# A change to a kernel

A Trainium2 kernel in raw Bass. Each change is traced through the code before it is run; then its result is given, and at the end why.

## The inputs

From the reference program:

~~~python
kernel_name = 'mk_seq_preln_d2_jaxref_r8_9b059a'
~~~

The reference program's inputs, by name, type and shape:

~~~text
L0_attn_x: bfloat16 [1, 2048, 256]
L0_attn_W_qkv: bfloat16 [256, 768]
L0_attn_b_qkv: bfloat16 [768]
L0_attn_W_out: bfloat16 [256, 256]
L0_attn_b_out: bfloat16 [256]
L0_ffn_router_w: float32 [2048, 256]
L0_ffn_router_b: float32 [2048]
L0_ffn_expert_w: float32 [8, 256, 256]
L0_ffn_expert_b: float32 [8, 256]
L1_attn_d_kv_w: float32 [64, 256]
L1_attn_d_kv_b: float32 [64]
L1_attn_u_k_w: float32 [2048, 64]
L1_attn_u_k_b: float32 [2048]
L1_attn_u_v_w: float32 [2048, 64]
L1_attn_u_v_b: float32 [2048]
L1_attn_d_q_w: float32 [64, 256]
L1_attn_d_q_b: float32 [64]
L1_attn_u_q_w: float32 [2048, 64]
L1_attn_u_q_b: float32 [2048]
L1_attn_qr_w: float32 [1024, 64]
L1_attn_qr_b: float32 [1024]
L1_attn_out_w: float32 [256, 2048]
L1_attn_out_b: float32 [256]
L1_ffn_SU_ug: float32 [256]
L1_ffn_SU_dp: float32 [1024]
L1_ffn_Wscale_ug: float32 [2048]
L1_ffn_Wscale_dp: float32 [256]
L1_ffn_W_up: float32 [1024, 256]
L1_ffn_W_gate: float32 [1024, 256]
L1_ffn_W_down: float32 [256, 1024]
~~~

## The kernel

This version passes the check below. Parts that the changes do not touch are left out, as marked.

~~~python
from contextlib import ExitStack
import concourse.bass as bass
from concourse import mybir
F32 = mybir.dt.float32
BF16 = mybir.dt.bfloat16
ACT = mybir.ActivationFunctionType
ALU = mybir.AluOpType
AX_X = mybir.AxisListType.X
P = 128
BANK = 512
EPS = 1e-5
MASKED = -1e30
class Signal:
    def __init__(self, sem):
        self.sem, self.n, self.trip, self.per = sem, 0, None, 0
    def by(self, ins, step=1):
        ins.then_inc(self.sem, step)
        self.n += step
        return self.n
    def lift(self, eng):
        eng.sem_inc(self.sem, 1)
        self.n += 1
    def wait(self, eng, n=None):
        n = self.n if n is None else n
        eng.wait_ge(self.sem, n if self.trip is None else self.trip * self.per + n)
    def enter(self, trip, per):
        self.trip, self.per, self.start = trip, per, self.n
    def leave(self, trips):
        assert self.n - self.start == self.per, (self.n - self.start, self.per)
        self.n, self.trip = self.start + trips * self.per, None
def decoder_two_layers(nc, x_in, wqk, bqk, wv, bv, wout, bout, rwT, rb, ewT, eb,
                       dlatT, blat, uq, uk, bq, uv, buv, qr1T, qr2T, br1, br2, outwT, outb,
                       su_ug, su_dp, ws_ug, ws_dp, wupT, wgateT, wdownT,
                       c_ident, c_mask, c_had, c_cos, c_sin, out):
    T, D = x_in.shape[1], x_in.shape[2]
    NT, KD, NB = T // P, D // P, T // BANK
    NH = wqk.shape[1]
    HD = 16
    E, O = 8, D
    C = 64
    DH = 128
    INTER = wupT.shape[1]
    NI = INTER // P
    pe, dve, act, pool, sp = nc.tensor, nc.vector, nc.scalar, nc.gpsimd, nc.sync
    top = ExitStack()
    def sb(ctx, name, shape, dt=F32):
        return ctx.enter_context(nc.sbuf_tensor(name, shape, dt))
    def signal(name):
        return Signal(top.enter_context(nc.semaphore(name)))
    with top:
        psS = top.enter_context(nc.psum_tensor("psS", [P, 4 * BANK], F32))
        psT = [top.enter_context(nc.psum_tensor(f"psT{i}", [P, BANK], F32)) for i in range(2)]
        psO = top.enter_context(nc.psum_tensor("psO", [P, BANK], F32))
        psP = top.enter_context(nc.psum_tensor("psP", [P, BANK], F32))
        psTb = [t[:, :].bitcast(BF16) for t in psT]
        s_load0, s_load1, s_load2, s_load3 = (signal(f"s_load{i}") for i in range(4))
        s_store = signal("s_store")
        s_dve = signal("s_dve")
        s_actc = signal("s_actc")
        s_pool = signal("s_pool")
# ... lines 61 to 63 left out
        s_mm = signal("s_mm")
        s_ev = signal("s_ev")
        s_eva = signal("s_eva")
        s_sc = signal("s_sc")
        s_nm = signal("s_nm")
        s_exp = signal("s_exp")
        s_tr = signal("s_tr")
        s_te = signal("s_te")
        s_tea = signal("s_tea")
        s_pv = signal("s_pv")
        s_on = signal("s_on")
# ... lines 75 to 80 left out
        for sig in (s_sc, s_tr, s_pv):
            sig.lift(pe)
        for sig in (s_nm, s_on, s_te):
            sig.lift(dve)
        for sig in (s_exp, s_tea):
            sig.lift(act)
        s_pool.lift(pool)
        def link(ins):
            s_dve.by(ins)
            s_dve.wait(dve)
        def load(sig, dst, src, eng=None):
            sig.by((eng or sp).dma_start(dst, src), 16)
        def broadcast(src):
            return src.partition_broadcast(P)
        ident = sb(top, "ident", [P, P])
        identb = sb(top, "identb", [P, P], BF16)
        x1 = sb(top, "x1", [P, NT, D], BF16)
        x2 = sb(top, "x2", [P, NT, D])
# ... lines 99 to 101 left out
        load(s_load0, ident[:, :], c_ident)
        def layernorm(x, h):
            for t in range(NT):
                ins = dve.bn_stats(stats[:, t, :], x[:, t, :])
            link(ins)
            for t in range(NT):
                ins = dve.bn_aggr(mv[:, t, :], stats[:, t, :])
            link(ins)
            s_ln.by(dve.tensor_scalar(rstd[:, :], mv[:, :, 1], EPS, None, ALU.add))
            s_ln.wait(act)
            s_sq.by(act.activation(rstd[:, :], rstd[:, :], ACT.Sqrt))
            s_sq.wait(dve)
            link(dve.reciprocal(rstd[:, :], rstd[:, :]))
            for t in range(NT):
                s_h.by(dve.tensor_scalar(h[:, t, :], x[:, t, :], mv[:, t, 0:1], rstd[:, t:t + 1],
                                         ALU.subtract, ALU.mult))
        def to_features(h, hT, idn, dt):
            per = 4 if dt == F32 else 8
            first = s_h.n - NT
            jobs = [(t, k) for k in range(KD) for t in range(NT)]
            freed = [(s_ev, s_ev.n), (s_eva, s_eva.n)]
            for g in range(len(jobs) // per):
                bank = psT[g % 2][:, :] if dt == F32 else psTb[g % 2]
                freed[g % 2][0].wait(pe, freed[g % 2][1])
                for n, (t, k) in enumerate(jobs[g * per:(g + 1) * per]):
                    s_h.wait(pe, first + t + 1)
                    ins = pe.transpose(bank[:, n * P:(n + 1) * P], h[:, t, k * P:(k + 1) * P], idn)
                s_mm.by(ins)
                t0, k0 = jobs[g * per]
                dst = hT[:, k0, t0 * P:(t0 + per) * P]
                if g % 2:
                    s_mm.wait(act)
                    freed[1] = (s_eva, s_eva.by(act.copy(dst, bank[:, 0:per * P])))
                else:
                    s_mm.wait(dve)
                    freed[0] = (s_ev, s_ev.by(dve.tensor_copy(dst, bank[:, 0:per * P])))
            s_eva.wait(pe)
            s_ev.wait(pe)
        def attend(tiles, per, idn, score, P2, PT, value, width, store):
# ... lines 141 to 160 left out
            def exps(n, banks):
                b = n % 2
                i, keys = tiles[n]
                start = s_exp.n
                s_nm.wait(act)
                if n >= 2:
                    s_tr.wait(act, normed[n - 2][0])
                    s_on.wait(act, normed[n - 2][1])
                else:
                    s_tr.wait(act, self_tr[0])
                for j in range(banks):
                    w = min(BANK, keys - j * BANK)
                    s_exp.by(act.activation(P2[:, b, j * BANK:j * BANK + w], psS[:, j * BANK:j * BANK + w], ACT.Exp,
                                            bias=nmax[:, b:b + 1], scale=1.0, accum_out=den[:, b, j:j + 1]))
                scored[n] = (start, s_exp.n)
            def back(n, middle):
                i, keys = tiles[n]
                b = n % 2
                blocks = keys // P
                groups = [(g, min(per, blocks - g)) for g in range(0, blocks, per)]
                copied = []
                for q, (g0, cnt) in enumerate(groups):
                    s_exp.wait(pe, scored[n][1] if q == 0 else scored[n][0] + 1)
                    bank_free[q % 2][0].wait(pe, bank_free[q % 2][1])
                    bank = psT[q % 2][:, :] if per == 4 else psTb[q % 2]
                    for m in range(cnt):
                        ins = pe.transpose(bank[:, m * P:(m + 1) * P], P2[:, b, (g0 + m) * P:(g0 + m + 1) * P], idn)
                    s_tr.by(ins)
                    dst = PT[:, q, 0:cnt * P]
                    use_act = q in (0, 3) if len(groups) > 1 else True
                    if q == 1:
                        middle()
                    eng = act if use_act else dve
                    s_tr.wait(eng)
                    s_pv.wait(eng, pv_done[0])
                    src = bank[:, 0:cnt * P]
                    if use_act:
                        bank_free[q % 2] = (s_tea, s_tea.by(act.copy(dst, src)))
                    else:
                        bank_free[q % 2] = (s_te, s_te.by(dve.tensor_copy(dst, src)))
                    copied.append(bank_free[q % 2])
                    if q >= 1:
                        sums(n, q - 1, groups, copied)
                if len(groups) == 1:
                    middle()
                sums(n, len(groups) - 1, groups, copied)
                banks = -(-keys // BANK)
                s_exp.wait(dve, scored[n][1])
                link(dve.reduce_sum(rden[:, b:b + 1], den[:, b, 0:banks], AX_X))
                link(dve.reciprocal(rden[:, b:b + 1], rden[:, b:b + 1]))
                s_pv.wait(dve)
                s_on.by(dve.tensor_scalar(store(i), psO[:, b * width:(b + 1) * width], rden[:, b:b + 1], None, ALU.mult))
                normed[n] = (s_tr.n, s_on.n)
                pv_done[0] = s_pv.n
            def sums(n, q, groups, copied):
                g0, cnt = groups[q]
                b = n % 2
                copied[q][0].wait(pe, copied[q][1])
                if q == 0:
                    s_on.wait(pe, on_before[0])
                for m in range(cnt):
                    ins = pe.matmul(psO[:, b * width:(b + 1) * width], PT[:, q, m * P:(m + 1) * P], value(g0 + m),
                                    start=(g0 + m == 0), stop=(g0 + m == groups[-1][0] + groups[-1][1] - 1))
                if q == len(groups) - 1:
                    s_pv.by(ins)
                    on_before[0] = s_on.n + 1
# ... lines 227 to 238 left out
        pmax = sb(top, "pmax", [P, 4])
        nmax = sb(top, "nmax", [P, 2])
        den = sb(top, "den", [P, 2, 4])
        rden = sb(top, "rden", [P, 2])
        with ExitStack() as L:
# ... lines 244 to 259 left out
            PT = sb(L, "PT0", [P, 2, 8 * P], BF16)
# ... lines 261 to 321 left out
                def score(i, j, w):
                    last = (j + 1) * BANK >= (i + 1) * P
                    ins = pe.matmul(psS[:, j * BANK:j * BANK + w], qT[:, i * P:(i + 1) * P],
                                    kT[:, j * BANK:j * BANK + w], start=True, stop=not last)
                    if last:
                        ins = pe.matmul(psS[:, i * P:(i + 1) * P], identb[:, :], maskb[:, :], start=False, stop=True)
                    return ins
# ... lines 329 to 355 left out
        with ExitStack() as L:
            hB = sb(L, "hB", [P, NT, D], BF16)
            hBT = sb(L, "hBT", [P, KD, T], BF16)
            EO = E * O
# ... lines 360 to 373 left out
            def split3(dst, src):
                for s in range(3):
                    link(dve.tensor_copy(dst[s], src))
                    if s < 2:
                        link(dve.tensor_tensor(src, src, dst[s], ALU.subtract))
# ... lines 379 to 389 left out
            def products(bank, t, parts, q, cols):
                for s in range(3):
                    for k in range(KD):
                        pe.matmul(bank, hBT[:, k, t * P:(t + 1) * P], parts[s][:, k, cols],
                                  start=(s == 0 and k == 0), stop=False)
                for s in range(3):
                    ins = pe.matmul(bank, onesb[:, :], b3[s][:, q, cols], start=False, stop=(s == 2))
                return ins
            def logits(t):
                s_lc.wait(pe)
                for j in range(4):
                    s_lg.by(products(psS[:, j * BANK:(j + 1) * BANK], t, rw3, 0, slice(j * BANK, (j + 1) * BANK)))
            def experts(t):
                s_mix.wait(pe)
                for j, bank in enumerate((psT[0], psT[1], psO, psP)):
                    s_ex.by(products(bank[:, :], t, ew3, 1, slice(j * BANK, (j + 1) * BANK)))
            logits(0)
            for t in range(NT):
# ... lines 408 to 425 left out
                s_gap.by(dve.tensor_tensor(gap[:, :], hi4[:, 3, :], lo4[:, 3, :], ALU.subtract))
                s_gap.wait(act)
                act.activation(w12[:, 0, :], gap[:, :], ACT.Sigmoid)
                s_sig.by(act.activation(w12[:, 1, :], gap[:, :], ACT.Sigmoid, scale=-1.0))
# ... lines 430 to 448 left out
        with ExitStack() as L:
            ctx1 = sb(L, "ctx1", [P, NT, NH * C])
            BT = sb(L, "BT", [P, NH // 2, D])
            M = ExitStack()
            latT = sb(M, "latT", [P, T])
            kvtok = sb(M, "kvtok", [P, NT, C])
            blat_s = sb(M, "blat_s", [P, 1])
            with ExitStack() as N:
# ... lines 457 to 459 left out
                outb_s = sb(N, "outb_s", [P, D])
                bout1 = sb(N, "bout1", [P, D])
                hC = sb(N, "hC", [P, NT, D])
                hCT = sb(N, "hCT", [P, KD, T])
# ... lines 464 to 472 left out
                layernorm(x2, hC)
# ... lines 474 to 480 left out
                s_ev.by(dve.tensor_scalar(latT[:, :], psS[:, :], blat_s[:, 0:1], None, ALU.add))
                s_ev.wait(pe)
                for g in range(NT // 4):
                    s_ev.wait(pe)
                    for m in range(4):
                        ins = pe.transpose(psT[0][:, m * P:(m + 1) * P], latT[:, (4 * g + m) * P:(4 * g + m + 1) * P], ident[:, :])
                    s_mm.by(ins)
                    s_mm.wait(dve)
                    s_ev.by(dve.tensor_copy(kvtok[:, 4 * g:4 * g + 4, :],
                                            psT[0][:, :].rearrange("p (m c) -> p m c", c=P)[:, :, C:2 * C]))
                for h in range(NH):
# ... lines 492 to 494 left out
                    s_ev.by(dve.tensor_copy(BT[(h % 2) * C:(h % 2 + 1) * C, h // 2, :], psO[0:C, 0:D]))
# ... lines 496 to 500 left out
                link(dve.tensor_tensor(bout1[:, :], psP[:, 0:D], outb_s[:, :], ALU.add))
                for t in range(NT):
                    ins = dve.tensor_tensor(x2[:, t, :], x2[:, t, :], bout1[:, :], ALU.add)
                link(ins)
                nc.all_engine_barrier()
            uq_a = sb(M, "uq_a", [P, NH, C])
            uk_a = sb(M, "uk_a", [P, NH, C])
            bq_a = sb(M, "bq_a", [P, NH])
            qr1_a = sb(M, "qr1_a", [P, NH, C])
            qr2_a = sb(M, "qr2_a", [P, NH, C])
            br1_a = sb(M, "br1_a", [P, NH])
            br2_a = sb(M, "br2_a", [P, NH])
            cos_s = sb(M, "cos_s", [P, T])
            sin_s = sb(M, "sin_s", [P, T])
            beta = sb(M, "beta", [C, NH])
            uq_h = sb(M, "uq_h", [P, C])
            uk_h = sb(M, "uk_h", [P, C])
            wr1 = sb(M, "wr1", [P, P])
            wr2 = sb(M, "wr2", [P, P])
            fold = sb(M, "fold", [C, C])
            t1 = sb(M, "t1", [P, BANK])
            t2 = sb(M, "t2", [P, BANK])
            qT = sb(M, "qT1", [P, T])
            kT = sb(M, "kT1", [P, T])
            P2 = sb(M, "P21", [P, 2, T])
            PT = sb(M, "PT1", [P, 4, 4 * P])
            load(s_load3, uq_a[:, :, :], uq.rearrange("(h p) n -> p h n", p=P))
            load(s_load3, uk_a[:, :, :], uk.rearrange("(h p) n -> p h n", p=P))
            load(s_load3, bq_a[:, :], bq)
            for half in range(2):
                rows = slice(half * C, (half + 1) * C)
                load(s_load3, qr1_a[rows, :, :], qr1T)
                load(s_load3, qr2_a[rows, :, :], qr2T)
                load(s_load3, br1_a[rows, :], br1)
                load(s_load3, br2_a[rows, :], br2)
            load(s_load3, cos_s[:, :], c_cos)
            load(s_load3, sin_s[:, :], c_sin)
            pool.memset(wr1[:, :], 0.0)
            s_pool.by(pool.memset(wr2[:, :], 0.0))
            s_pool.wait(pool)
            s_load3.wait(pe)
            s_load3.wait(dve)
            s_load3.wait(pool)
            for h in range(NH):
                ins = pe.matmul(psP[0:C, h:h + 1], uk_a[:, h, :], bq_a[:, h:h + 1], start=True, stop=True)
            s_mm.by(ins)
            s_mm.wait(dve)
            dve.tensor_copy(beta[:, :], psP[0:C, 0:NH])
            s_ev.by(dve.tensor_copy(kT[0:C, :], latT[C:2 * C, :]))
            s_ev.wait(dve)
            s_ev.wait(pe)
            SCALE = float(DH + C) ** -0.5
            tiles = [(i, T) for i in range(NT)]
            per_trip = {
                s_sc: NT * NB, s_exp: NT * NB, s_nm: NT, s_pv: NT, s_on: NT, s_dve: 3 * NT,
                s_tr: NT * NB, s_te: NT * NB // 2, s_tea: NT * NB // 2, s_mm: 1 + 3 * NB, s_ev: 1 + 4 * NB, s_pool: 6 + NB,
            }
            with nc.Fori(0, NH) as h:
                for sig, per in per_trip.items():
                    sig.enter(h, per)
                s_mm.wait(pool)
                s_pool.wait(pool)
                one = bass.ds(h, 1)
                flat = lambda a: a.rearrange("p a n -> p (a n)")
                s_pool.by(pool.tensor_copy(uq_h[:, :], flat(uq_a[:, one, :])))
                s_pool.by(pool.tensor_copy(uk_h[:, :], flat(uk_a[:, one, :])))
                for w, src in ((wr1, qr1_a), (wr2, qr2_a)):
                    for half in range(2):
                        rows = slice(half * C, (half + 1) * C)
                        s_pool.wait(pool)
                        s_pool.by(pool.tensor_copy(w[rows, rows], flat(src[rows, one, :])))
                s_pool.wait(pe)
                s_on.wait(pe)
                s_mm.by(pe.matmul(psO[0:C, 0:C], uq_h[:, :], uk_h[:, :], start=True, stop=True))
                s_mm.wait(dve)
                s_ev.by(dve.tensor_copy(fold[:, :], psO[0:C, 0:C]))
                s_ev.wait(pe)
                s_sc.wait(dve)
                folded = s_ev.n
                for j in range(NB):
                    cols = slice(j * BANK, (j + 1) * BANK)
                    s_ev.wait(pe)
                    s_mm.by(pe.matmul(psT[0][:, :], wr1[:, :], latT[:, cols], start=True, stop=True))
                    s_mm.by(pe.matmul(psT[1][:, :], wr2[:, :], latT[:, cols], start=True, stop=True))
                    s_mm.by(pe.matmul(psP[0:C, :], fold[:, :], latT[0:C, cols], start=True, stop=True))
                    s_mm.wait(dve, s_mm.n - 2)
                    s_pool.wait(dve)
                    s_ev.by(dve.scalar_tensor_tensor(out=t1[:, :], in0=psT[0][:, :], scalar=br1_a[:, one],
                                                     in1=cos_s[:, cols], op0=ALU.add, op1=ALU.mult))
                    s_mm.wait(dve, s_mm.n - 1)
                    s_ev.by(dve.scalar_tensor_tensor(out=t2[:, :], in0=psT[1][:, :], scalar=br2_a[:, one],
                                                     in1=sin_s[:, cols], op0=ALU.add, op1=ALU.mult))
                    s_mm.wait(dve)
                    s_ev.by(dve.tensor_scalar(qT[0:C, cols], psP[0:C, :], beta[:, one], SCALE, ALU.add, ALU.mult))
                    s_ev.wait(dve, s_ev.n - 1)
                    s_ev.by(dve.tensor_tensor(qT[C:2 * C, cols], t1[0:C, :], t2[0:C, :], ALU.add))
                    s_ev.wait(pool, s_ev.n - 2)
                    s_pool.wait(pool)
                    if j == 0:
                        s_sc.wait(pool)
                    s_pool.by(pool.tensor_tensor(kT[C:2 * C, cols], t1[C:2 * C, :], t2[C:2 * C, :], ALU.add))
                s_ev.wait(pe)
                s_pool.wait(pe)
                def score(i, j, w):
                    return pe.matmul(psS[:, j * BANK:j * BANK + w], qT[:, i * P:(i + 1) * P],
                                     kT[:, j * BANK:j * BANK + w], start=True, stop=True)
                attend(tiles, 4, ident[:, :], score, P2, PT,
                       lambda m: kvtok[:, m, :], C, lambda i: ctx1[:, i, bass.ds(h * C, C)])
                for sig in per_trip:
                    sig.leave(NH)
            nc.all_engine_barrier()
            M.close()
            with ExitStack() as N:
                cT = sb(N, "cT", [P, NH // 2, P])
                KB = NH // 2
                for t in range(NT):
                    for g in range(KB // 4):
                        s_ev.wait(pe)
                        for m in range(4):
                            ins = pe.transpose(psT[g][:, m * P:(m + 1) * P], ctx1[:, t, (4 * g + m) * P:(4 * g + m + 1) * P], ident[:, :])
                        s_mm.by(ins)
                        s_mm.wait(dve)
                        s_ev.by(dve.tensor_copy(cT[:, 4 * g:4 * g + 4, :], psT[g][:, :].rearrange("p (m c) -> p m c", c=P)))
                    s_ev.wait(pe)
                    for m in range(KB):
                        ins = pe.matmul(psO[:, 0:D], cT[:, m, :], BT[:, m, :], start=(m == 0), stop=(m == KB - 1))
                    s_mm.by(ins)
                    s_mm.wait(dve)
                    s_ev.by(dve.tensor_tensor(x2[:, t, :], x2[:, t, :], psO[:, 0:D], ALU.add))
                s_ev.wait(dve)
                nc.all_engine_barrier()
        with ExitStack() as L:
# ... lines 633 to 656 left out
            s_load4.wait(dve)
            s_load4.wait(act)
            link(dve.tensor_scalar(wsd[:, :], wsd[:, :], float(INTER) ** -0.5, None, ALU.mult))
            def minus(a, b):
                return bin(a & b).count("1") % 2
# ... lines 662 to 716 left out
def kernel(**inputs):
# ... lines 718 to 721 left out
    T, D = a["L0_attn_x"].shape[1:]
    NH, HD, C, DH, E = 16, 16, 64, 128, 8
    lay = {}
# ... lines 725 to 728 left out
    bq, bk = b[0:D].reshape(NH, HD), b[D:2 * D].reshape(NH, HD)
# ... lines 730 to 763 left out
    cos, sin = np.cos(angle), np.sin(angle)
    scale = np.float32((DH + C) ** -0.5)
    cos2, sin2 = np.concatenate([cos, cos]), np.concatenate([-sin, sin])
    lay["cos"] = np.concatenate([cos2 * scale, cos2]).astype(np.float32)
    lay["sin"] = np.concatenate([sin2 * scale, sin2]).astype(np.float32)
    nc = bacc.Bacc("TRN2", target_bir_lowering=False, num_devices=1)
    arrays, args = {}, []
    for name, v in lay.items():
        v = np.ascontiguousarray(v)
        arrays[f"in_{name}"] = v
        args.append(nc.dram_tensor(f"in_{name}", v.shape, mybir.dt.from_np(v.dtype), kind="ExternalInput").ap())
    out = nc.dram_tensor("out_x", (1, T, D), F32, kind="ExternalOutput").ap()
# ... lines 776 to 779 left out
~~~

## The check

Each version is built for the chip and then run in the instruction-level simulator with its race detector on. The run must end, and the outputs must be finite and agree with the reference within bounds. A version can fail by a data race, a semaphore race, a deadlock, NaN or inf, wrong values, a read of memory that it has not written, or a refusal by the build. The simulator fills memory that was never written with NaN and refuses most reads of bytes that still belong to an earlier tile.

## Change 1, to the kernel above

~~~diff
--- before.py
+++ after.py
@@ -3,6 +3,7 @@
 from concourse import mybir
 F32 = mybir.dt.float32
 BF16 = mybir.dt.bfloat16
+F32R = mybir.dt.float32r
 ACT = mybir.ActivationFunctionType
 ALU = mybir.AluOpType
 AX_X = mybir.AxisListType.X
@@ -31,7 +32,7 @@
 def decoder_two_layers(nc, x_in, wqk, bqk, wv, bv, wout, bout, rwT, rb, ewT, eb,
                        dlatT, blat, uq, uk, bq, uv, buv, qr1T, qr2T, br1, br2, outwT, outb,
                        su_ug, su_dp, ws_ug, ws_dp, wupT, wgateT, wdownT,
-                       c_ident, c_mask, c_had, c_cos, c_sin, out):
+                       c_ident, c_mask, c_had, c_trig, out):
     T, D = x_in.shape[1], x_in.shape[2]
     NT, KD, NB = T // P, D // P, T // BANK
     NH = wqk.shape[1]
@@ -94,7 +95,6 @@
             return src.partition_broadcast(P)
         ident = sb(top, "ident", [P, P])
         identb = sb(top, "identb", [P, P], BF16)
-        x1 = sb(top, "x1", [P, NT, D], BF16)
         x2 = sb(top, "x2", [P, NT, D])
         stats = sb(top, "stats", [P, NT, 6])
         mv = sb(top, "mv", [P, NT, 2])
@@ -236,10 +236,12 @@
                     back(n, lambda: exps(n + 1, nb))
                 else:
                     back(n, lambda: None)
+        first_layer = ExitStack()
         pmax = sb(top, "pmax", [P, 4])
         nmax = sb(top, "nmax", [P, 2])
         den = sb(top, "den", [P, 2, 4])
         rden = sb(top, "rden", [P, 2])
+        x1 = sb(first_layer, "x1", [P, NT, D], BF16)
         with ExitStack() as L:
             hA = sb(L, "hA", [P, NT, D], BF16)
             hAT = sb(L, "hAT", [P, KD, T], BF16)
@@ -446,21 +448,32 @@
                 s_mix.by(ins)
             s_mix.wait(dve)
             nc.all_engine_barrier()
+        first_layer.close()
         with ExitStack() as L:
-            ctx1 = sb(L, "ctx1", [P, NT, NH * C])
-            BT = sb(L, "BT", [P, NH // 2, D])
-            M = ExitStack()
-            latT = sb(M, "latT", [P, T])
-            kvtok = sb(M, "kvtok", [P, NT, C])
-            blat_s = sb(M, "blat_s", [P, 1])
+            SLOTS = NH + 1
+            SCALE = float(DH + C) ** -0.5
+            latent, rotary = slice(C, 2 * C), slice(0, C)
+            lat_hi = sb(L, "lat_hi", [P, T], F32R)
+            lat_lo = sb(L, "lat_lo", [P, T], F32R)
+            kv_both = sb(L, "kv_both", [P, NT, 2 * C], F32R)
+            BT = sb(L, "BT", [P, SLOTS, D])
+            fold_hi = sb(L, "fold_hi", [C, SLOTS, C], F32R)
+            fold_lo = sb(L, "fold_lo", [C, SLOTS, C], F32R)
+            beta = sb(L, "beta", [P, SLOTS])
+            qr_hi = [sb(L, f"qr_hi{r}", [P, SLOTS, C], F32R) for r in range(2)]
+            qr_lo = [sb(L, f"qr_lo{r}", [P, SLOTS, C], F32R) for r in range(2)]
+            br = [sb(L, f"br{r}", [P, SLOTS]) for r in range(2)]
+            trig = sb(L, "trig", [P, T])
+            load(s_load3, trig[:, :], c_trig)
+            for r, src in enumerate((br1, br2)):
+                for half in (rotary, latent):
+                    load(s_load3, br[r][half, 0:NH], src)
             with ExitStack() as N:
                 outw_s = sb(N, "outw_s", [P, NH, D])
                 uv_s = sb(N, "uv_s", [P, NH, C])
                 buv_s = sb(N, "buv_s", [P, NH])
                 outb_s = sb(N, "outb_s", [P, D])
-                bout1 = sb(N, "bout1", [P, D])
-                hC = sb(N, "hC", [P, NT, D])
-                hCT = sb(N, "hCT", [P, KD, T])
+                blat_s = sb(N, "blat_s", [P, 1])
                 dlat_s = sb(N, "dlat_s", [P, KD, P])
                 load(s_load2, dlat_s[:, :, :], dlatT.rearrange("(k p) n -> p k n", p=P))
                 load(s_load2, blat_s[:, :], blat)
@@ -470,6 +483,10 @@
                 load(s_load2, outb_s[:, :], broadcast(outb))
                 s_load2.wait(pe)
                 s_load2.wait(dve)
+                hC = sb(N, "hC", [P, NT, D])
+                hCT = sb(N, "hCT", [P, KD, T])
+                latf_s = sb(N, "latf", [P, T])
+                latf = latf_s[:, :]
                 layernorm(x2, hC)
                 to_features(hC, hCT, ident[:, :], F32)
                 for j in range(NB):
@@ -478,157 +495,295 @@
                                         start=(k == 0), stop=(k == KD - 1))
                 s_mm.by(ins)
                 s_mm.wait(dve)
-                s_ev.by(dve.tensor_scalar(latT[:, :], psS[:, :], blat_s[:, 0:1], None, ALU.add))
-                s_ev.wait(pe)
+                link(dve.tensor_scalar(latf, psS[:, :], blat_s[:, 0:1], None, ALU.add))
+                link(dve.tensor_copy(lat_hi[:, :], latf))
+                link(dve.tensor_tensor(lat_lo[:, :], latf, lat_hi[:, :].bitcast(F32), ALU.subtract))
+                s_dve.wait(pe)
                 for g in range(NT // 4):
                     s_ev.wait(pe)
                     for m in range(4):
-                        ins = pe.transpose(psT[0][:, m * P:(m + 1) * P], latT[:, (4 * g + m) * P:(4 * g + m + 1) * P], ident[:, :])
+                        ins = pe.transpose(psT[0][:, m * P:(m + 1) * P], latf[:, (4 * g + m) * P:(4 * g + m + 1) * P], ident[:, :])
                     s_mm.by(ins)
                     s_mm.wait(dve)
-                    s_ev.by(dve.tensor_copy(kvtok[:, 4 * g:4 * g + 4, :],
-                                            psT[0][:, :].rearrange("p (m c) -> p m c", c=P)[:, :, C:2 * C]))
+                    kv = psT[0][:, :].rearrange("p (m c) -> p m c", c=P)[:, :, C:2 * C]
+                    link(dve.tensor_copy(kv_both[:, 4 * g:4 * g + 4, 0:C], kv))
+                    s_ev.by(dve.tensor_tensor(kv_both[:, 4 * g:4 * g + 4, C:2 * C], kv,
+                                              kv_both[:, 4 * g:4 * g + 4, 0:C].bitcast(F32), ALU.subtract))
                 for h in range(NH):
                     s_ev.wait(pe)
                     s_mm.by(pe.matmul(psO[0:C, 0:D], uv_s[:, h, :], outw_s[:, h, :], start=True, stop=True))
                     s_mm.wait(dve)
-                    s_ev.by(dve.tensor_copy(BT[(h % 2) * C:(h % 2 + 1) * C, h // 2, :], psO[0:C, 0:D]))
+                    dve.tensor_copy(BT[0:C, h + 1, :], psO[0:C, 0:D])
+                    s_ev.by(dve.tensor_copy(BT[C:2 * C, h + 1, :], psO[0:C, 0:D]))
+                link(dve.memset(BT[:, 0, :], 0.0))
                 for h in range(NH):
                     ins = pe.matmul(psP[:, 0:D], buv_s[:, h:h + 1].broadcast_to([P, P]), outw_s[:, h, :],
                                     start=(h == 0), stop=(h == NH - 1))
                 s_mm.by(ins)
                 s_mm.wait(dve)
-                link(dve.tensor_tensor(bout1[:, :], psP[:, 0:D], outb_s[:, :], ALU.add))
+                link(dve.tensor_tensor(outb_s[:, :], psP[:, 0:D], outb_s[:, :], ALU.add))
                 for t in range(NT):
-                    ins = dve.tensor_tensor(x2[:, t, :], x2[:, t, :], bout1[:, :], ALU.add)
+                    ins = dve.tensor_tensor(x2[:, t, :], x2[:, t, :], outb_s[:, :], ALU.add)
                 link(ins)
                 nc.all_engine_barrier()
-            uq_a = sb(M, "uq_a", [P, NH, C])
-            uk_a = sb(M, "uk_a", [P, NH, C])
-            bq_a = sb(M, "bq_a", [P, NH])
-            qr1_a = sb(M, "qr1_a", [P, NH, C])
-            qr2_a = sb(M, "qr2_a", [P, NH, C])
-            br1_a = sb(M, "br1_a", [P, NH])
-            br2_a = sb(M, "br2_a", [P, NH])
-            cos_s = sb(M, "cos_s", [P, T])
-            sin_s = sb(M, "sin_s", [P, T])
-            beta = sb(M, "beta", [C, NH])
-            uq_h = sb(M, "uq_h", [P, C])
-            uk_h = sb(M, "uk_h", [P, C])
-            wr1 = sb(M, "wr1", [P, P])
-            wr2 = sb(M, "wr2", [P, P])
-            fold = sb(M, "fold", [C, C])
-            t1 = sb(M, "t1", [P, BANK])
-            t2 = sb(M, "t2", [P, BANK])
-            qT = sb(M, "qT1", [P, T])
-            kT = sb(M, "kT1", [P, T])
-            P2 = sb(M, "P21", [P, 2, T])
-            PT = sb(M, "PT1", [P, 4, 4 * P])
-            load(s_load3, uq_a[:, :, :], uq.rearrange("(h p) n -> p h n", p=P))
-            load(s_load3, uk_a[:, :, :], uk.rearrange("(h p) n -> p h n", p=P))
-            load(s_load3, bq_a[:, :], bq)
-            for half in range(2):
-                rows = slice(half * C, (half + 1) * C)
-                load(s_load3, qr1_a[rows, :, :], qr1T)
-                load(s_load3, qr2_a[rows, :, :], qr2T)
-                load(s_load3, br1_a[rows, :], br1)
-                load(s_load3, br2_a[rows, :], br2)
-            load(s_load3, cos_s[:, :], c_cos)
-            load(s_load3, sin_s[:, :], c_sin)
-            pool.memset(wr1[:, :], 0.0)
-            s_pool.by(pool.memset(wr2[:, :], 0.0))
-            s_pool.wait(pool)
-            s_load3.wait(pe)
-            s_load3.wait(dve)
-            s_load3.wait(pool)
-            for h in range(NH):
-                ins = pe.matmul(psP[0:C, h:h + 1], uk_a[:, h, :], bq_a[:, h:h + 1], start=True, stop=True)
-            s_mm.by(ins)
-            s_mm.wait(dve)
-            dve.tensor_copy(beta[:, :], psP[0:C, 0:NH])
-            s_ev.by(dve.tensor_copy(kT[0:C, :], latT[C:2 * C, :]))
-            s_ev.wait(dve)
-            s_ev.wait(pe)
-            SCALE = float(DH + C) ** -0.5
-            tiles = [(i, T) for i in range(NT)]
-            per_trip = {
-                s_sc: NT * NB, s_exp: NT * NB, s_nm: NT, s_pv: NT, s_on: NT, s_dve: 3 * NT,
-                s_tr: NT * NB, s_te: NT * NB // 2, s_tea: NT * NB // 2, s_mm: 1 + 3 * NB, s_ev: 1 + 4 * NB, s_pool: 6 + NB,
-            }
-            with nc.Fori(0, NH) as h:
-                for sig, per in per_trip.items():
-                    sig.enter(h, per)
-                s_mm.wait(pool)
-                s_pool.wait(pool)
-                one = bass.ds(h, 1)
-                flat = lambda a: a.rearrange("p a n -> p (a n)")
-                s_pool.by(pool.tensor_copy(uq_h[:, :], flat(uq_a[:, one, :])))
-                s_pool.by(pool.tensor_copy(uk_h[:, :], flat(uk_a[:, one, :])))
-                for w, src in ((wr1, qr1_a), (wr2, qr2_a)):
-                    for half in range(2):
-                        rows = slice(half * C, (half + 1) * C)
-                        s_pool.wait(pool)
-                        s_pool.by(pool.tensor_copy(w[rows, rows], flat(src[rows, one, :])))
-                s_pool.wait(pe)
-                s_on.wait(pe)
-                s_mm.by(pe.matmul(psO[0:C, 0:C], uq_h[:, :], uk_h[:, :], start=True, stop=True))
-                s_mm.wait(dve)
-                s_ev.by(dve.tensor_copy(fold[:, :], psO[0:C, 0:C]))
-                s_ev.wait(pe)
-                s_sc.wait(dve)
-                folded = s_ev.n
-                for j in range(NB):
-                    cols = slice(j * BANK, (j + 1) * BANK)
-                    s_ev.wait(pe)
-                    s_mm.by(pe.matmul(psT[0][:, :], wr1[:, :], latT[:, cols], start=True, stop=True))
-                    s_mm.by(pe.matmul(psT[1][:, :], wr2[:, :], latT[:, cols], start=True, stop=True))
-                    s_mm.by(pe.matmul(psP[0:C, :], fold[:, :], latT[0:C, cols], start=True, stop=True))
-                    s_mm.wait(dve, s_mm.n - 2)
-                    s_pool.wait(dve)
-                    s_ev.by(dve.scalar_tensor_tensor(out=t1[:, :], in0=psT[0][:, :], scalar=br1_a[:, one],
-                                                     in1=cos_s[:, cols], op0=ALU.add, op1=ALU.mult))
-                    s_mm.wait(dve, s_mm.n - 1)
-                    s_ev.by(dve.scalar_tensor_tensor(out=t2[:, :], in0=psT[1][:, :], scalar=br2_a[:, one],
-                                                     in1=sin_s[:, cols], op0=ALU.add, op1=ALU.mult))
-                    s_mm.wait(dve)
-                    s_ev.by(dve.tensor_scalar(qT[0:C, cols], psP[0:C, :], beta[:, one], SCALE, ALU.add, ALU.mult))
-                    s_ev.wait(dve, s_ev.n - 1)
-                    s_ev.by(dve.tensor_tensor(qT[C:2 * C, cols], t1[0:C, :], t2[0:C, :], ALU.add))
-                    s_ev.wait(pool, s_ev.n - 2)
-                    s_pool.wait(pool)
-                    if j == 0:
-                        s_sc.wait(pool)
-                    s_pool.by(pool.tensor_tensor(kT[C:2 * C, cols], t1[C:2 * C, :], t2[C:2 * C, :], ALU.add))
-                s_ev.wait(pe)
-                s_pool.wait(pe)
-                def score(i, j, w):
-                    return pe.matmul(psS[:, j * BANK:j * BANK + w], qT[:, i * P:(i + 1) * P],
-                                     kT[:, j * BANK:j * BANK + w], start=True, stop=True)
-                attend(tiles, 4, ident[:, :], score, P2, PT,
-                       lambda m: kvtok[:, m, :], C, lambda i: ctx1[:, i, bass.ds(h * C, C)])
-                for sig in per_trip:
-                    sig.leave(NH)
-            nc.all_engine_barrier()
-            M.close()
+            qk_hi = [sb(L, f"qk_hi{b}", [P, 2, T], F32R) for b in range(2)]
+            qk_lo = [sb(L, f"qk_lo{b}", [P, 2, T], F32R) for b in range(2)]
             with ExitStack() as N:
-                cT = sb(N, "cT", [P, NH // 2, P])
-                KB = NH // 2
-                for t in range(NT):
-                    for g in range(KB // 4):
-                        s_ev.wait(pe)
-                        for m in range(4):
-                            ins = pe.transpose(psT[g][:, m * P:(m + 1) * P], ctx1[:, t, (4 * g + m) * P:(4 * g + m + 1) * P], ident[:, :])
-                        s_mm.by(ins)
-                        s_mm.wait(dve)
-                        s_ev.by(dve.tensor_copy(cT[:, 4 * g:4 * g + 4, :], psT[g][:, :].rearrange("p (m c) -> p m c", c=P)))
-                    s_ev.wait(pe)
-                    for m in range(KB):
-                        ins = pe.matmul(psO[:, 0:D], cT[:, m, :], BT[:, m, :], start=(m == 0), stop=(m == KB - 1))
+                uq_s = sb(N, "uq_s", [P, NH, C])
+                uk_s = sb(N, "uk_s", [P, NH, C])
+                bq_s = sb(N, "bq_s", [P, NH])
+                qr_s = [sb(N, f"qr_s{r}", [P, NH, C]) for r in range(2)]
+                load(s_load3, uq_s[:, :, :], uq.rearrange("(h p) n -> p h n", p=P))
+                load(s_load3, uk_s[:, :, :], uk.rearrange("(h p) n -> p h n", p=P))
+                load(s_load3, bq_s[:, :], bq)
+                for r, src in enumerate((qr1T, qr2T)):
+                    for half in (rotary, latent):
+                        load(s_load3, qr_s[r][half, :, :], src)
+                s_load3.wait(pe)
+                s_load3.wait(dve)
+                for r in range(2):
+                    dve.tensor_scalar(qr_s[r][rotary, :, :], qr_s[r][rotary, :, :], SCALE, None, ALU.mult)
+                    link(dve.tensor_scalar(br[r][rotary, 0:NH], br[r][rotary, 0:NH], SCALE, None, ALU.mult))
+                    link(dve.tensor_copy(qr_hi[r][:, 0:NH, :], qr_s[r][:, :, :]))
+                    link(dve.tensor_tensor(qr_lo[r][:, 0:NH, :], qr_s[r][:, :, :], qr_hi[r][:, 0:NH, :].bitcast(F32), ALU.subtract))
+                for g in range(2):
+                    bank = psT[g]
+                    for m in range(8):
+                        ins = pe.matmul(bank[0:C, m * C:(m + 1) * C], uq_s[:, 8 * g + m, :], uk_s[:, 8 * g + m, :],
+                                        start=True, stop=True)
                     s_mm.by(ins)
                     s_mm.wait(dve)
-                    s_ev.by(dve.tensor_tensor(x2[:, t, :], x2[:, t, :], psO[:, 0:D], ALU.add))
-                s_ev.wait(dve)
+                    heads = slice(8 * g, 8 * g + 8)
+                    src = bank[0:C, :].rearrange("p (h c) -> p h c", c=C)
+                    link(dve.tensor_copy(fold_hi[:, heads, :], src))
+                    link(dve.tensor_tensor(fold_lo[:, heads, :], src, fold_hi[:, heads, :].bitcast(F32), ALU.subtract))
+                for h in range(NH):
+                    ins = pe.matmul(psP[0:C, h:h + 1], uk_s[:, h, :], bq_s[:, h:h + 1], start=True, stop=True)
+                s_mm.by(ins)
+                s_mm.wait(dve)
+                dve.memset(beta[:, :], 0.0)
+                link(dve.tensor_copy(beta[latent, 0:NH], psP[0:C, 0:NH]))
+                for row in (beta, *br):
+                    dve.tensor_copy(row[:, NH:SLOTS], row[:, 0:1])
+                for w in (fold_hi, fold_lo, *qr_hi, *qr_lo):
+                    link(dve.tensor_copy(w[:, NH:SLOTS, :], w[:, 0:1, :].bitcast(F32)))
+                for b in range(2):
+                    dve.tensor_copy(qk_hi[b][latent, 1, :], lat_hi[latent, :].bitcast(F32))
+                    link(dve.tensor_copy(qk_lo[b][latent, 1, :], lat_lo[latent, :].bitcast(F32)))
                 nc.all_engine_barrier()
+            wr_hi = [sb(L, f"wr_hi{r}", [P, P], F32R) for r in range(2)]
+            wr_lo = [sb(L, f"wr_lo{r}", [P, P], F32R) for r in range(2)]
+            fh = sb(L, "fh", [C, 2, C], F32R)
+            fl = sb(L, "fl", [C, 2, C], F32R)
+            rot = [sb(L, f"rot{r}", [C, 2, BANK]) for r in range(2)]
+            qlat = sb(L, "qlat", [P, BANK])
+            prob = sb(L, "prob", [P, 2, T])
+            probT = sb(L, "probT", [P, NT, 2 * P], F32R)
+            cT = sb(L, "cT", [P, P])
+            s_wt = signal("s_wt")
+            s_pj = signal("s_pj")
+            s_pd = signal("s_pd")
+            s_qk = signal("s_qk")
+            s_m0 = signal("s_m0")
+            s_hi = signal("s_hi")
+            s_lo = signal("s_lo")
+            s_rd = signal("s_rd")
+            s_ct = signal("s_ct")
+            s_op = signal("s_op")
+            s_ac = signal("s_ac")
+            for w in (*wr_hi, *wr_lo):
+                link(dve.tensor_scalar(w[:, :], ident[:, :], 0.0, None, ALU.mult))
+            s_dve.wait(pool)
+            for sig, eng in ((s_wt, pool), (s_qk, pool), (s_pj, pe), (s_op, pe), (s_pd, dve), (s_m0, dve), (s_hi, act),
+                             (s_lo, dve), (s_rd, dve), (s_ct, dve), (s_ac, dve)):
+                sig.lift(eng)
+            def take_weights(slot):
+                s_pj.wait(pool)
+                s_qk.wait(pool)
+                flat = lambda a: a.rearrange("p a n -> p (a n)")
+                for r in range(2):
+                    for w, src in ((wr_hi[r], qr_hi[r]), (wr_lo[r], qr_lo[r])):
+                        for rows in (rotary, latent):
+                            s_wt.wait(pool)
+                            s_wt.by(pool.tensor_copy(w[rows, rows], flat(src[rows, slot, :])))
+                for w, src in ((fh, fold_hi), (fl, fold_lo)):
+                    s_wt.wait(pool)
+                    s_wt.by(pool.tensor_copy(w[:, :, :], src[:, slot, :].broadcast_to([C, 2, C])))
+            def project(piece, slot, b):
+                j, kind = divmod(piece, 3)
+                cols = slice(j * BANK, (j + 1) * BANK)
+                s_ac.wait(pe)
+                s_pd.wait(pe)
+                s_wt.wait(pe)
+                if kind < 2:
+                    pe.matmul(psP[:, :], wr_lo[kind][:, :], lat_hi[:, cols], start=True, stop=False)
+                    pe.matmul(psP[:, :], wr_hi[kind][:, :], lat_lo[:, cols], start=False, stop=False)
+                    s_pj.by(pe.matmul(psP[:, :], wr_hi[kind][:, :], lat_hi[:, cols], start=False, stop=True))
+                else:
+                    pe.matmul(psP[:, :], fl[:, :, :].rearrange("p a n -> p (a n)"), lat_hi[0:C, cols], start=True, stop=False)
+                    pe.matmul(psP[:, :], fh[:, :, :].rearrange("p a n -> p (a n)"), lat_lo[0:C, cols], start=False, stop=False)
+                    s_pj.by(pe.matmul(psP[:, :], fh[:, :, :].rearrange("p a n -> p (a n)"), lat_hi[0:C, cols], start=False, stop=True))
+                s_pj.wait(dve)
+                s_qk.wait(dve)
+                if kind < 2:
+                    for m, rows in enumerate((rotary, latent)):
+                        ins = dve.scalar_tensor_tensor(out=rot[kind][:, m, :], in0=psP[rows, :], scalar=br[kind][rows, slot],
+                                                       in1=trig[(rotary, latent)[kind], cols], op0=ALU.add, op1=ALU.mult)
+                    s_pd.by(ins)
+                else:
+                    dve.tensor_scalar(qlat[latent, :], psP[latent, :], beta[latent, slot], SCALE, ALU.add, ALU.mult)
+                    s_sc.wait(dve)
+                    s_pd.by(dve.tensor_scalar(qk_hi[b][latent, 0, cols], psP[latent, :], beta[latent, slot], SCALE,
+                                              ALU.add, ALU.mult))
+                if kind == 0:
+                    return
+                s_pd.wait(pool)
+                s_sc.wait(pool)
+                s_qk.wait(pool)
+                if kind == 1:
+                    hi, lo, whole = qk_hi[b][rotary, :, cols], qk_lo[b][rotary, :, cols], rot[0][:, :, :]
+                    s_qk.by(pool.tensor_tensor(hi, whole, rot[1][:, :, :], ALU.add))
+                    s_qk.wait(pool)
+                    s_qk.by(pool.tensor_tensor(whole, whole, rot[1][:, :, :], ALU.add))
+                    s_qk.wait(pool)
+                else:
+                    hi, lo, whole = qk_hi[b][latent, 0, cols], qk_lo[b][latent, 0, cols], qlat[latent, :]
+                s_qk.by(pool.tensor_tensor(lo, whole, hi.bitcast(F32), ALU.subtract))
+            tok = {}
+            def scores(n, j):
+                b, i = (n // NT) % 2, n % NT
+                q, k = slice(i * P, (i + 1) * P), slice(j * BANK, (j + 1) * BANK)
+                bank = psS[:, j * BANK:(j + 1) * BANK]
+                s_exp.wait(pe, tok["exp"][j // 2])
+                if i == 0 and j == 0:
+                    s_qk.wait(pe)
+                pe.matmul(bank, qk_lo[b][:, 0, q], qk_hi[b][:, 1, k], start=True, stop=False)
+                pe.matmul(bank, qk_hi[b][:, 0, q], qk_lo[b][:, 1, k], start=False, stop=False)
+                s_sc.by(pe.matmul(bank, qk_hi[b][:, 0, q], qk_hi[b][:, 1, k], start=False, stop=True))
+            def half_max(n, half):
+                s_sc.wait(dve)
+                s_m0.by(dve.tensor_reduce(pmax[:, half:half + 1], psS[:, half * 2 * BANK:(half + 1) * 2 * BANK], AX_X, ALU.max))
+            def row_max(n):
+                s_m0.wait(dve)
+                s_exp.wait(dve)
+                s_nm.by(dve.tensor_reduce(nmax[:, n % 2:n % 2 + 1], pmax[:, 0:2], AX_X, ALU.max, negate=True))
+            def exponentials(n):
+                p = n % 2
+                s_nm.wait(act)
+                s_tr.wait(act, tok["tr"])
+                s_rd.wait(act, tok["rd"])
+                tok["exp"] = []
+                for half in range(2):
+                    cols = slice(half * 2 * BANK, (half + 1) * 2 * BANK)
+                    tok["exp"].append(s_exp.by(act.activation(prob[:, p, cols], psS[:, cols], ACT.Exp, bias=nmax[:, p:p + 1],
+                                                              scale=1.0, accum_out=den[:, p, half:half + 1])))
+            def turn(n, g):
+                p = n % 2
+                bank = psT[g % 2][:, :]
+                s_exp.wait(pe, tok["exp_now"][g // 2])
+                s_lo.wait(pe, tok["lo"][g % 2])
+                for m in range(4):
+                    ins = pe.transpose(bank[:, m * P:(m + 1) * P], prob[:, p, (4 * g + m) * P:(4 * g + m + 1) * P], ident[:, :])
+                s_tr.by(ins)
+                src = bank.rearrange("p (m q) -> p m q", q=P)
+                hi = probT[:, 4 * g:4 * g + 4, 0:P]
+                s_tr.wait(act)
+                s_pv.wait(act, tok["pv"][g])
+                s_hi.by(act.copy(hi, src))
+                return s_hi.n
+            def low(g, hi_at):
+                s_hi.wait(dve, hi_at)
+                src = psT[g % 2][:, :].rearrange("p (m q) -> p m q", q=P)
+                tok["lo"][g % 2] = s_lo.by(dve.tensor_tensor(probT[:, 4 * g:4 * g + 4, P:2 * P], src,
+                                                             probT[:, 4 * g:4 * g + 4, 0:P].bitcast(F32), ALU.subtract))
+            def context(n, g, lo_at):
+                s_lo.wait(pe, lo_at)
+                if g == 0:
+                    s_ct.wait(pe)
+                for m in range(4 * g, 4 * g + 4):
+                    ins = pe.matmul(psO[:, 0:2 * P], kv_both[:, m, :], probT[:, m, :], start=(m == 0), stop=(m == NT - 1))
+                tok["pv"][g] = s_pv.by(ins)
+            def output(n, slot):
+                i, p = n % NT, n % 2
+                s_ct.wait(pe)
+                s_pd.wait(pe)
+                s_ac.wait(pe)
+                s_op.by(pe.matmul(psP[:, 0:D], cT[:, :], BT[:, slot, :].rearrange("p a n -> p (a n)"), start=True, stop=True))
+                s_op.wait(dve)
+                s_rd.wait(dve)
+                s_ac.by(dve.scalar_tensor_tensor(out=x2[:, i, :], in0=psP[:, 0:D], scalar=rden[:, p:p + 1], in1=x2[:, i, :],
+                                                 op0=ALU.mult, op1=ALU.add))
+            def step(n, this, before, nxt):
+                i = n % NT
+                tok["exp_now"] = tok["exp"]
+                scores(n + 1, 0)
+                scores(n + 1, 1)
+                half_max(n + 1, 0)
+                h0 = turn(n, 0)
+                low(0, h0)
+                l0 = s_lo.n
+                scores(n + 1, 2)
+                h1 = turn(n, 1)
+                scores(n + 1, 3)
+                low(1, h1)
+                l1 = s_lo.n
+                half_max(n + 1, 1)
+                row_max(n + 1)
+                if 1 <= i <= 12:
+                    project(i - 1, nxt, (n // NT + 1) % 2)
+                h2 = turn(n, 2)
+                context(n, 0, l0)
+                low(2, h2)
+                l2 = s_lo.n
+                h3 = turn(n, 3)
+                tr_now = s_tr.n
+                exponentials(n + 1)
+                tok["tr"] = tr_now
+                low(3, h3)
+                l3 = s_lo.n
+                output(n - 1, before if i == 0 else this)
+                context(n, 1, l1)
+                context(n, 2, l2)
+                context(n, 3, l3)
+                p = n % 2
+                s_exp.wait(dve, tok["exp_now"][1])
+                link(dve.reduce_sum(den[:, p, 2:3], den[:, p, 0:2], AX_X))
+                tok["rd"] = s_rd.by(dve.reciprocal(rden[:, p:p + 1], den[:, p, 2:3]))
+                s_pv.wait(dve)
+                s_op.wait(dve)
+                s_ct.by(dve.tensor_reduce(cT[:, :], psO[:, 0:2 * P].rearrange("p (s q) -> p q s", s=2), AX_X, ALU.add))
+                if i == 0:
+                    take_weights(nxt)
+            first = slice(0, 1)
+            take_weights(first)
+            for piece in range(12):
+                project(piece, first, 0)
+            tok.update(exp=[s_exp.n] * 2, tr=s_tr.n, rd=s_rd.n, lo=[s_lo.n] * 2, pv=[s_pv.n] * 4)
+            for j in range(NB):
+                scores(0, j)
+                if j % 2:
+                    half_max(0, j // 2)
+            row_max(0)
+            exponentials(0)
+            tok["tr"] = s_tr.n
+            s_rd.by(dve.memset(rden[:, :], 0.0))
+            s_ct.by(dve.tensor_scalar(cT[:, :], ident[:, :], 0.0, None, ALU.mult))
+            tok["rd"] = s_rd.n
+            signals = (s_sc, s_exp, s_nm, s_pv, s_dve, s_tr, s_wt, s_pj, s_pd, s_qk, s_m0, s_hi, s_lo, s_rd, s_ct, s_op, s_ac)
+            PER_TILE = {s_sc: NB, s_exp: 2, s_nm: 1, s_pv: 4, s_dve: 1, s_tr: 4, s_m0: 2, s_hi: 4, s_lo: 4, s_rd: 1, s_ct: 1,
+                        s_op: 1, s_ac: 1}
+            PER_HEAD = {s_wt: 10, s_pj: 12, s_pd: 12, s_qk: 4 * NB}
+            with nc.Fori(0, NH // 2) as pair:
+                for sig in signals:
+                    sig.enter(pair, 2 * NT * PER_TILE[sig] if sig in PER_TILE else 2 * PER_HEAD[sig])
+                for n in range(2 * NT):
+                    slot = [bass.ds(pair * 2 + n // NT + more, 1) for more in range(2)]
+                    step(n, before=slot[0], this=slot[1], nxt=slot[1])
+                for sig in signals:
+                    sig.leave(NH // 2)
+            output(2 * NT - 1, slice(NH, NH + 1))
+            s_ac.wait(dve)
+            nc.all_engine_barrier()
         with ExitStack() as L:
             hD = sb(L, "hD", [P, NT, D])
             hDT = sb(L, "hDT", [P, KD, T])
@@ -762,10 +917,7 @@
     freq = (1.0 / np.float32(10000.0) ** (np.arange(0, C, 2, dtype=np.float32) / np.float32(C))).astype(np.float32)
     angle = (freq[:, None] * np.arange(T, dtype=np.float32)[None, :]).astype(np.float32)
     cos, sin = np.cos(angle), np.sin(angle)
-    scale = np.float32((DH + C) ** -0.5)
-    cos2, sin2 = np.concatenate([cos, cos]), np.concatenate([-sin, sin])
-    lay["cos"] = np.concatenate([cos2 * scale, cos2]).astype(np.float32)
-    lay["sin"] = np.concatenate([sin2 * scale, sin2]).astype(np.float32)
+    lay["trig"] = np.concatenate([cos, cos, -sin, sin]).astype(np.float32)
     nc = bacc.Bacc("TRN2", target_bir_lowering=False, num_devices=1)
     arrays, args = {}, []
     for name, v in lay.items():
~~~

### Trace

1. The hunks, in order.
- F32R is added. `c_cos, c_sin` become `c_trig`.
- `x1` moves from `top` to `first_layer`, closed after the first layer's last barrier.
- Layer two's setup splits the latent into `lat_hi`/`lat_lo`, and likewise `kv_both`, `fold_*` and `qr_*`. `BT` gets 17 slots, and `br`, `beta` and `trig` are new.
- The head loop becomes 8 trips of 32 unrolled `step`s over psS, psT, psO and psP. Eleven new semaphores appear, with `output` accumulating into `x2`.
- On the host, `lay["trig"]` stacks `cos, cos, -sin, sin`.

2. `x1` and its stack. `first_layer.close()` follows `nc.all_engine_barrier()`, and `pmax` to `rden` are entered before `x1`, so stack order holds. The `trig` and `br` loads are issued after that barrier, so they cannot land on live first-layer bytes. Closed.

3. Space. T=2048, and four banks hold E*O, so D=256.
- Top, about 17.8 KB: `x2` 16384, `ident` 512, `identb` 256, small items about 640.
- Persistent L: lat 16384, `kv_both` 8192, `BT` 17408, folds 8704, `qr` 17408, `trig` 8192, rows 204. That is 76492.
- `qk`: 65536.
- Late part: `wr` 2048, `fh`/`fl` 1024, `rot` 8192, `qlat` 2048, `prob` 16384, `probT` 16384, `cT` 512. That is 46592.
- The total is about 206.4 thousand bytes. The Trainium skill's SBUF page gives about 208 KiB usable, 212992 bytes. It fits, with over 6 KB spare.

4. Setup bytes: who writes slot 16 and slot 0? `row[:, NH:SLOTS]` copies slot 0 after the `link` on `beta`; `br` rows were linked earlier. `w[:, NH:SLOTS, :]` follows linked writes. `BT[:, 0, :]` is memset and `BT[0:C, h + 1]`, `BT[C:2 * C, h + 1]` fill 1 to 16. A barrier precedes PE's reads. `trig`, `br` and the new staging tiles are covered by `s_load3.wait(dve)` and `s_load3.wait(pe)`. All written before read.

5. Loop counts. Per step: `s_sc` 4, `s_exp` 2, `s_nm` 1, `s_pv` 4, `s_dve` 1 (one `link`), `s_tr` 4, `s_m0` 2, `s_hi` and `s_lo` 4, the rest 1. `take_weights` raises `s_wt` 2*2*2+2 = 10. Projection raises `s_pj` and `s_pd` 12 each, and `s_qk` 3 for kind 1 plus 1 for kind 2, times 4 = 16. Every `leave` assertion holds.

6. Could the carried `tok` values deadlock on trip 1? At step 0, `tok["pv"]` holds the prologue count N, so the wait becomes per+N: all contexts of trip 0. Those were issued on PE before and depend on nothing of trip 1. `lo`, `tr` and `rd` behave likewise; `exp` is the pair from `exponentials(0)`, whose trip-1 counterpart is `exponentials(32)` of trip 0. No cycle.

7. PSUM ownership, step n.
- psS: `scores(n+1, j)` waits on `tok["exp"][j // 2]`; `half_max` waits for all scores issued; the exponentials wait on `s_nm`.
- psT: `turn` waits on `s_lo` of the bank's last `low`, and `low` follows `s_hi`, so ACT, DVE and PE take turns.
- psO: `context` group 0 waits on `s_ct`; the reduction waits on `s_pv`.
- psP: both `project` and `output` wait on `s_pd` and `s_ac`.
No pair of engines is left unordered.

8. SBUF reuse. `probT` hi waits on `tok["pv"][g]`; lo follows via `s_hi`. `prob` waits on `tok["tr"]`, the transposes of n-1 using the same parity. `cT` is overwritten after `s_op.wait(dve)`. `den` waits on `tok["rd"]`. `rot` and `qlat` rewrites wait on `s_qk`. Writes to `qk_*[b]` are for the other head's buffer and also wait on `s_sc`. Ordered.

9. Indices. `output(n - 1, before)` at i=0 uses slot h, which holds head h-1's B. At n=-1 the zero `rden`, `cT` and `BT` slot add nothing to `x2[:, 15, :]`. The final call uses slot 16, head 15. `scores(32, ...)` reads buffer 0, projected from slot 16 on the last trip, finite spare work.

10. Arithmetic. Rotary q comes from latent rows 0:64 and carries SCALE through `qr_s` and `br`; latent q gets it in `project`. `psO` columns 0:128 and 128:256 are summed, and the doubled `BT` adds the hi and lo value halves. Values agree.

11. Operand legality in `project`, kind 0 and 1:
`scalar=br[kind][rows, slot]`, `in1=trig[(rotary, latent)[kind], cols]`, for `rows` in rotary (0:64) then latent (64:128).
- kind 0, m=0: `br` starts at partition 0, `trig` at 0. Equal.
- kind 0, m=1: `br[0][64:128]` against `trig[0:64]`. The starts are 64 and 0.
- kind 1, m=0: `br[1][0:64]` against `trig[64:128]`. The starts are 0 and 64.
Both are SBUF; `in0` is psP in PSUM. Is this a hang? The skill's VectorE page needs two SBUF tensor inputs for that, and here there is one, so no hang follows. But the same page says the compiler back end compares the start partitions of a `scalar_tensor_tensor`'s SBUF inputs, pointer scalar included, and refuses with NCC_IBIR297 when they differ. The exemption is a scalar in PSUM; `br` is `sb(L, ...)`, so it does not apply. The old code had `br1_a[:, one]` and `cos_s[:, cols]` both at 0.

12. Other engine operands. Pool touches only SBUF. `pool.tensor_tensor(lo, whole, hi...)` starts both inputs at 0 (kind 1) or both at 64 (kind 2). `output` has `rden` and `x2` at 0. PE operands pair F32R with F32R, or F32 with F32. Only step 11 stands.

13. Weighing. Ordering, counts, space and values all close. The riskiest runtime access, psP shared by `project` and `output`, is closed by `s_pd.wait(pe)` and `s_ac.wait(pe)`. The mismatched starts in step 11 appear in the very first `project(0, first, 0)`, at m=1, independent of schedule. The forecast is that the build refuses that instruction; the doubt is whether this build applies the back end's check.

Verdict before the run: the build refuses it (chance of passing: 42 in 100).

### Result

The version failed with a data race.

~~~text
RaceCondition: Single-core race (core 0)
WRITE(beta) without proper synchronization with prior op WRITE(beta) which is DVE instruction #2611, but this WRITE is only synchronized with DVE instructions through #2610.
Prior Instruction I-4755 : DVE Memset wait:S[s_mm]>=141 out=[dt.float32@beta_set:[[17, 128], [1, 17]]] mode=Const constant=0 
Current Instruction I-4756 : DVE TensorCopy out=[dt.float32@beta_set+1088:[[17, 64], [1, 16]]] in=[dt.float32@psP_set:[[512, 64], [1, 16]]]  update:S[s_dve]++1
~~~

## Trying a fix

The message puts two Vector writes to `beta` side by side: I-4755, #2611, is `dve.memset(beta[:, :], 0.0)` over 128 partitions and 17 columns; I-4756 is `dve.tensor_copy(beta[latent, 0:NH], psP[0:C, 0:NH])` over 64 partitions and 16 columns. Offset 1088 is 64 rows of 17 elements, so every byte of the copy lies inside the memset. `s_mm.wait(dve)` precedes both, and the memset raises no semaphore. The copy is therefore ordered only behind #2610; its own `s_dve` increment comes too late. The change widened `beta` and added this memset. The repair can make Vector wait for the memset before the copy, which `link` does. The other printed unlinked setup writes are disjoint or have a completed `link` before their bytes are used again. The build accepted this version before the run, so step 11's refusal did not occur.

~~~diff
--- before.py
+++ after.py
@@ -562,5 +562,5 @@
                 s_mm.by(ins)
                 s_mm.wait(dve)
-                dve.memset(beta[:, :], 0.0)
+                link(dve.memset(beta[:, :], 0.0))
                 link(dve.tensor_copy(beta[latent, 0:NH], psP[0:C, 0:NH]))
                 for row in (beta, *br):
~~~

The added increment and wait place the memset's completion before the overlapping copy, and the existing link then covers the reads of `beta`. Both lie before the head loop, so the base of `s_dve` rises by one while its count per step stays 1; no space changes. The remaining risk is that the race stopped the run before any head of layer two was computed, so a later fault in the loop or wrong values may still show. The loop's recounted orders favour a pass. Chance of passing: 73 in 100.

The patched version passed the check.

The run confirms that one `link` on the memset clears the reported race, and no second fault showed in the head loop; the patched version was not run on a chip. It cures the fault as the check defines it, with an order between the two overlapping writes that the code had left out. It gives up no part of the change. The printed code shows no other place to mend.

## Why change 1 failed

The rule that decides the case comes from the message: two overlapping writes on the Vector engine need a wait or an explicit drain between them, and the engine's program order alone does not satisfy the check. `link` increments and waits after its own instruction, so the one around the copy covers only what follows it. The old code wrote `beta` once, with no memset, so there was no such pair to order.

On a chip, the Trainium skill's VectorE page models an instruction as held until earlier Vector instructions have finished when its output's start quadrant differs from the last output's into that memory. Here that is quadrant 2 after quadrant 0, so by that model the copy starts after the memset and only the checker objects. The model is undocumented by the vendor, and this pair is not run on a chip.

The trace in hindsight. Step 4 is where the fault was missed. It says "`row[:, NH:SLOTS]` copies slot 0 after the `link` on `beta`", asking only whether bytes were written before being read. It passed over the bare memset before that `link`, and never asked whether the two overlapping DVE writes were ordered. The neighbouring `link(dve.memset(BT[:, 0, :], 0.0))` shows the habit. Step 1 is false where it calls `beta` new: the old code had it as `[C, NH]`, and the change widened it to `[P, SLOTS]` and added the memset.

Step 11 predicted a refusal, from a rule the VectorE page attributes to the compiler back end. The `scalar_tensor_tensor` with unequal starts is unchanged in the patched version, which passed, so this check did not refuse it.

Step 13's "Ordering, counts, space and values all close" is therefore false as to ordering. The sums in step 3 and the counts in step 5 recount correctly.

When a change makes the Vector engine write the same bytes twice, as with a whole-buffer memset followed by a partial fill, check that a wait that covers the first write or an explicit drain stands between the two, such as a wait for an increment on the first write or on a later compute instruction of that engine ahead of the second; a `link` on the fill comes too late.
